# A change to a kernel

A Trainium2 kernel in raw Bass. Each change is traced through the code before it is run; then its result is given, and at the end why.

## The inputs

From the reference program:

~~~python
kernel_name = 'mk_xattn_ffn_d2_seqx_r4_33d37f'
~~~

The reference program's inputs, by name, type and shape:

~~~text
x: float32 [8, 256, 256]
ctx_1024: float32 [8, 256, 256]
L0_xattn_ln1_w: float32 [256]
L0_xattn_ln1_b: float32 [256]
L0_xattn_ln2_w: float32 [256]
L0_xattn_ln2_b: float32 [256]
L0_xattn_Wq: float32 [256, 1024]
L0_xattn_Wkv: float32 [256, 2048]
L0_xattn_Wo: float32 [1024, 256]
L0_ffn_w_router: float32 [16, 256]
L0_ffn_gate_up_proj: float32 [16, 256, 1024]
L0_ffn_down_proj: float32 [16, 512, 256]
L0_ffn_w_gate: float32 [512, 256]
L0_ffn_w_up: float32 [512, 256]
L0_ffn_w_down: float32 [256, 512]
L1_xattn_Wq: float32 [256, 256]
L1_xattn_bq: float32 [256]
L1_xattn_Wk: float32 [256, 256]
L1_xattn_bk: float32 [256]
L1_xattn_Wv: float32 [256, 256]
L1_xattn_bv: float32 [256]
L1_xattn_Wo: float32 [256, 256]
L1_xattn_bo: float32 [256]
L1_ffn_gate_w: float32 [8, 256]
L1_ffn_w_gate: float32 [8, 1024, 256]
L1_ffn_w_up: float32 [8, 1024, 256]
L1_ffn_w_down: float32 [8, 256, 1024]
~~~

## The kernel

This version passes the check below. Parts that the changes do not touch are left out, as marked.

~~~python
import math
from contextlib import ExitStack
import concourse.bass as bass
from concourse import mybir
F32 = mybir.dt.float32
F32R = mybir.dt.float32r
BF16 = mybir.dt.bfloat16
I32 = mybir.dt.int32
U32 = mybir.dt.uint32
ALU = mybir.AluOpType
ACT = mybir.ActivationFunctionType
AX = mybir.AxisListType
P = 128
EPS = 1e-5
# ... lines 15 to 18 left out
        self.eng, self.sem, self.n = eng, sem, 0
# ... lines 20 to 26 left out
def wait(eng, sem, value):
    if not isinstance(value, int) or value > 0:
        eng.wait_ge(sem, value)
# ... lines 30 to 42 left out
def attend_latents(nc, g, io):
    NB, S, D, KC = g.NB, g.S, g.D, g.KC
    N = 2 * S
    NC = N // P
    DH = 64
    PAIRS, GROUPS = 8, 4
    INNER = PAIRS * P
    QSCALE = 1.0 / DH ** 0.5
    with ExitStack() as ctx:
        def sb(name, shape, dt=F32):
            return ctx.enter_context(nc.sbuf_tensor(name, shape, dt))
        def psum(name, shape):
            return ctx.enter_context(nc.psum_tensor(name, shape, F32))
        def sem(name):
            return ctx.enter_context(nc.semaphore(name))
        ctx_in, lat, xn = sb("a_ctx_in", [P, 2, D]), sb("a_lat", [P, 2, D]), sb("a_xn", [P, 4, D])
        stats, mv, rstd = sb("a_stats", [P, 6, 6]), sb("a_mv", [P, 6, 2]), sb("a_rstd", [P, 6])
        var, tmp, guess = sb("a_var", [P, 4]), sb("a_tmp", [P, 4]), sb("a_guess", [P, 4], I32)
        affine, zeros = sb("a_affine", [P, 4, KC]), sb("a_zeros", [P, D])
        full = sb("a_full", [P, KC, N])
# ... lines 63 to 69 stand in the diff
        q_hh = [sb(f"a_q_hh{i}", [P, 2, S], F32R) for i in range(2)]
        q_l = [sb(f"a_q_l{i}", [P, 2, S], F32R) for i in range(2)]
        halves = [slice(0, DH), slice(DH, P)]
# ... lines 73 to 78 stand in the diff
        o_h, o_l = sb("a_o_h", [P, PAIRS, S], F32R), sb("a_o_l", [P, PAIRS, S], F32R)
        scores = [psum(f"a_s{i}", [P, N]) for i in range(2)]
        turned_p = [psum(f"a_t{i}", [P, NC, P]) for i in range(2)]
        out_p, k_p, v_p = psum("a_out_p", [P, 2, S]), psum("a_k_p", [P, N]), psum("a_v_p", [P, 2, 2 * P])
        q_p = psum("a_q_p", [P, N])
        loaded, const_in, zeroed, stored = sem("a_loaded"), sem("a_const_in"), sem("a_zeroed"), sem("a_stored")
        w_in = [sem(f"a_w_in{i}") for i in range(2)]
        wh_set, w_ready, ident_set, chain = sem("a_wh_set"), sem("a_w_ready"), sem("a_ident_set"), sem("a_chain")
        normed, inputs_turned, filled = sem("a_normed"), sem("a_inputs_turned"), sem("a_filled")
# ... lines 88 to 94 left out
        y_done, added = sem("a_y_done"), sem("a_added")
# ... lines 96 to 105 left out
        with nc.Block() as block:
            @block.sync
            def _(sp):
# ... lines 109 to 133 left out
                for i in range(2, PIECES + OUT_PIECES):
                    load_piece(i)
# ... lines 136 to 144 stand in the diff
                    pool.wait_ge(kvh_set, KC * b + kc + 1)
                    pool.tensor_tensor(kvT_l[bp][:, kc, :], full[:, kc, :], kvT_h[bp][:, kc, :],
                                       ALU.subtract).then_inc(kvl_set, 1)
# ... lines 148 to 163 left out
                def step(b, bp, first, last):
                    for r in range(PAIRS):
                        if r in (5, 6) and last < 2:
                            low_kv(b + 1, 1 - bp, r - 5)
                        if r >= 2:
                            low_o(b, r - 2)
                        elif not first:
                            low_o(b - 1, PAIRS + r - 2)
# ... lines 172 to 226 left out
                def turn(b, r, j):
                    s = PAIRS * b + r
                    pe.wait_ge(exp_set, 4 * s + j + 1)
                    wait(pe, odd_set if j % 2 else even_set, 2 * s + j // 2)
                    for c in range(NC):
                        ins = pe.transpose(turned_p[j % 2][:, c, :], probs[j][:, c * P:(c + 1) * P], g.ident[:, :])
                    ins.then_inc(t_done, 1)
# ... lines 234 to 397 left out
                high_o(NB - 1, PAIRS - 1)
# ... lines 399 to 405 stand in the diff
                    link(dve.tensor_scalar(guess[:, 0:n], guess[:, 0:n], -1, 0x5f3759df, ALU.mult, ALU.add))
                def newton(n, src, dst, half):
# ... lines 408 to 457 left out
                def fill(b, kc):
                    dve.wait_ge(inputs_turned, KC * b + kc + 1)
                    wait(dve, kvl_set, KC * (b - 1) + kc + 1)
                    for which in range(2):
                        at = slice(which * S, (which + 1) * S)
# ... lines 463 to 468 stand in the diff
                        ins = dve.scalar_tensor_tensor(q_l[r % 2][half, h, :], q_p[half, 0:S], QSCALE,
                                                       q_hh[r % 2][half, h, :], ALU.mult, ALU.subtract)
# ... lines 471 to 491 left out
                def set_out(b, r):
# ... lines 493 to 496 left out
                    dve.wait_ge(invT_set, s + 1)
                    dve.tensor_tensor(o_full[r % 4][:, :], out_p[:, 0, :], inverse_T[:, :], ALU.mult).then_inc(o_set, 1)
                def add(b):
                    dve.wait_ge(y_done, b + 1)
                    rows = g.x[:, bass.ds(2 * b, 2), :]
# ... lines 502 to 509 stand in the diff
                        if prev:
# ... lines 511 to 540 left out
                batches(dve, NB, step)
                invert(NB - 1, PAIRS - 1)
# ... lines 543 to 548 stand in the diff
            return [ctx.enter_context(nc.sbuf_tensor(f"{name}_{what}{i}", shape, dt)) for i in range(2)]
        def sem(what):
            return ctx.enter_context(nc.semaphore(f"{name}_{what}"))
        self.g = g
        NT = g.NT
        def of_tiles(what, shape):
            return ctx.enter_context(nc.sbuf_tensor(f"{name}_{what}", shape, F32))
        self.stats, self.mv = of_tiles("stats", [P, NT, 6]), of_tiles("mv", [P, NT, 2])
        self.std, self.rstd, self.tmp = of_tiles("std", [P, NT]), of_tiles("rstd", [P, NT]), of_tiles("tmp", [P, NT])
        self.xn = sb("xn", [P, 2, g.D], F32)
        self.full = sb("full", [P, g.KC, g.S], F32)
        self.have_var, self.have_std, self.normed = sem("have_var"), sem("have_std"), sem("normed")
        self.turned, self.filled = sem("turned"), sem("filled")
        self.high, self.low, self.chain = sem("high"), sem("low"), sem("chain")
# ... lines 563 to 572 left out
    def root(self, act):
        act.wait_ge(self.have_var, 1)
        act.activation(self.std[:, :], self.mv[:, :, 1], ACT.Sqrt, bias=self.g.eps[:, 0:1]).then_inc(self.have_std, 1)
    def apply(self, dve, b, par):
        wait(dve, self.turned, b - 1)
        for t in range(2):
            ins = dve.tensor_scalar(self.xn[par][:, t, :], self.g.x[:, bass.ds(2 * b + t, 1), :],
                                    self.mv[:, bass.ds(2 * b + t, 1), 0:1], self.rstd[:, bass.ds(2 * b + t, 1)],
                                    ALU.subtract, ALU.mult)
        ins.then_inc(self.normed, 1)
    def turn(self, pe, b, par):
        pe.wait_ge(self.normed, b + 1)
        wait(pe, self.filled, b - 1)
        for kc in range(self.g.KC):
            for t in range(2):
                ins = pe.transpose(self.ps[par][:, kc, t * P:(t + 1) * P],
                                   self.xn[par][:, t, kc * P:(kc + 1) * P], self.g.ident[:, :])
        ins.then_inc(self.turned, 1)
    def fill(self, dve, b, par):
        dve.wait_ge(self.turned, b + 1)
        dve.tensor_copy(self.full[par][:, :, :], self.ps[par][:, :, :]).then_inc(self.filled, 1)
    def take_high(self, act, b, par):
        act.wait_ge(self.filled, b + 1)
        act.activation(self.g.xT_h[:, :, bass.ds(b * self.g.S, self.g.S)], self.full[par][:, :, :],
                       ACT.Copy).then_inc(self.high, 1)
    def take_low(self, pool, b, par):
        at = bass.ds(b * self.g.S, self.g.S)
        pool.wait_ge(self.high, b + 1)
        pool.tensor_tensor(self.g.xT_l[:, :, at], self.full[par][:, :, :], self.g.xT_h[:, :, at],
                           ALU.subtract).then_inc(self.low, 1)
def batches(eng, NB, step):
    def body(i, first, last):
# ... lines 605 to 693 stand in the diff
            return ctx.enter_context(nc.sbuf_tensor(name, shape, dt))
        def psum(name, shape):
            return ctx.enter_context(nc.psum_tensor(name, shape, F32))
        def sem(name):
            return ctx.enter_context(nc.semaphore(name))
        top, score = sb("r_top", [P, NT]), sb("r_score", [P, NT])
        order, first = sb("r_order", [P, E]), sb("r_first", [P, NT])
        hot, hot_b = sb("r_hot", [P, NT, E]), sb("r_hot_b", [P, NT, E], BF16)
        before_w, ones_w = sb("r_before_w", [P, P], BF16), sb("r_ones_w", [P, P], BF16)
        within, sums = sb("r_within", [P, NT, E]), [sb(f"r_sums{i}", [P, NT, E]) for i in range(2)]
# ... lines 704 to 712 left out
        rows, rowsT = [sb(f"e_rows{i}", [P, D]) for i in range(AHEAD)], [sb(f"e_rowsT{i}", [P, KC, P]) for i in range(2)]
        w_in, w_out = [sb(f"e_w_in{i}", [P, KC, 2 * F]) for i in range(AHEAD)], [sb(f"e_w_out{i}", [P, FC, D]) for i in range(AHEAD)]
        e_silu, e_hidden = [sb(f"e_silu{i}", [P, FC, P]) for i in range(2)], [sb(f"e_hidden{i}", [P, FC, P]) for i in range(2)]
        result = [sb(f"e_result{i}", [P, D]) for i in range(2)]
        stats, mv = sb("g_stats", [P, TILES, 6]), sb("g_mv", [P, TILES, 2])
# ... lines 718 to 731 stand in the diff
        high, low, summed, added = sem("s_high"), sem("s_low"), sem("s_summed"), sem("s_added")
# ... lines 733 to 737 left out
        stored = [sem(f"e_stored{i}") for i in range(2)]
        routed = [sem(f"g_routed{i}") for i in range(GROUPS)]
        rstd_set, normed = sem("g_rstd_set"), sem("g_normed")
        turned, xh_set, xl_set = sem("g_turned"), sem("g_xh_set"), sem("g_xl_set")
        raw_in, raw_set, wh_set, wl_set = sem("g_raw_in"), sem("g_raw_set"), sem("g_wh_set"), sem("g_wl_set")
# ... lines 743 to 746 left out
        with nc.Block() as block:
            @block.sync
            def _(sp):
                def load_weights(j):
# ... lines 751 to 753 left out
                    sp.dma_start(w_in[q][:, :, :], in_dram[:, bass.ds(expert, 1), :, :]).then_inc(w_in_in[q], 16)
                    wait(sp, e_summed, j - AHEAD + 1)
                    sp.dma_start(w_out[q][:, :, :], out_dram[:, bass.ds(expert, 1), :, :]).then_inc(w_out_in[q], 16)
# ... lines 757 to 764 stand in the diff
                sp.dma_start(g.bias_o[:, :], io["L1_xattn_bo"].partition_broadcast(P)).then_inc(raw_in, 16)
                sp.wait_ge(blocks_set, 1)
                load_weights(0)
                sp.wait_ge(hidden_set, FC * EARLY - 4)
# ... lines 769 to 772 left out
                sp.wait_ge(hidden_set, FC * EARLY)
                load_weights(2)
                for j in range(AHEAD, BLOCKS):
                    load_rows(j)
# ... lines 777 to 782 stand in the diff
                          allow_small_or_imprecise_dtypes=True).then_inc(const_set, 1)
# ... lines 784 to 788 left out
                for t in range(NT):
                    pool.wait_ge(scaled, t + 1)
                    pool.indirect_dma_start(g.rows_in[:, :], bass.IndirectOffsetOnAxis(ap=g.row_of[:, t:t + 1], axis=0),
# ... lines 792 to 798 stand in the diff
                for par in range(2):
                    pool.wait_ge(stored[par], 16 * len(range(par, BLOCKS, 2)))
                for t in range(NT):
                    if t < TILES * EARLY:
                        pool.wait_ge(added, t // TILES + 1)
# ... lines 804 to 809 left out
            def _(pe):
# ... lines 811 to 819 left out
                def down(grp):
                    pe.wait_ge(low, FC * (grp + 1))
                    wait(pe, added, grp)
                    passes = [(h, w, c) for c in range(FC)
                              for h, w in ((hid_h, sw_h), (hid_h, sw_l), (hid_l, sw_h))]
                    for t in range(TILES):
                        for k, (h, w, c) in enumerate(passes):
# ... lines 827 to 837 stand in the diff
                    pe.wait_ge(hot_set, 1)
# ... lines 839 to 861 left out
                def turn_sums(b):
                    pe.wait_ge(normed, b + 1)
                    wait(pe, xl_set, b - 1)
                    for kc in range(KC):
                        for t in range(2):
# ... lines 867 to 875 stand in the diff
                turn_rows(0)
# ... lines 877 to 886 left out
                contract(BLOCKS - 1)
# ... lines 888 to 894 stand in the diff
            @block.scalar
            def _(act):
# ... lines 897 to 904 left out
                def weigh_rows(tiles):
                    for t in tiles:
                        act.activation(g.xn[:, t, :], g.xn[:, t, :], ACT.Copy, scale=score[:, t:t + 1]).then_inc(scaled, 1)
# ... lines 908 to 911 left out
                def apply(b):
# ... lines 913 to 915 left out
                    for t in range(2):
                        i = b % 2 * 2 + t
                        ins = act.activation(xn[b % 2][:, t, :], g.x[:, 2 * b + t, :], ACT.Identity,
                                             bias=shift[grp % 2][:, i:i + 1], scale=rstd[grp % 2][:, i:i + 1])
                    ins.then_inc(normed, 1)
# ... lines 921 to 941 stand in the diff
                    act.activation(e_silu[j % 2][:, :, :], gate_ps[j % 2][:, :].rearrange("p (c t) -> p c t", t=P),
# ... lines 943 to 956 left out
            def _(dve):
# ... lines 958 to 960 left out
                def along(ap, n):
                    return ap.unsqueeze(2).to_broadcast([P, ap.shape[-1], n])
                def running(bufs, at, n):
                    src, k = 0, 1
                    while k < n:
# ... lines 966 to 968 left out
                        src, k = 1 - src, 2 * k
                    return bufs[src]
# ... lines 971 to 979 stand in the diff
                        link(dve.tensor_tensor(hot[:, :, :], hot[:, :, :], along(first[:, :], E), ALU.is_equal))
                        dve.tensor_copy(hot_b[:, :, :], hot[:, :, :]).then_inc(hot_set, 1)
# ... lines 982 to 1004 left out
                    elif part == 4:
# ... lines 1006 to 1008 left out
# ... lines 1009 to 1017 stand in the diff
                    dve.tensor_tensor(hidden[n % 2][:, :], up_ps[n % 2][:, :], silu[n % 2][:, :], ALU.mult).then_inc(hidden_set, 1)
# ... lines 1019 to 1024 stand in the diff
                        dve.wait_ge(routed[grp], 16 * TILES)
                    for i in range(2):
                        at = slice(grp * TILES + 2 * i, grp * TILES + 2 * i + 2)
                        ins = dve.tensor_tensor(g.x[:, at, :], g.x[:, at, :], sum_ps[i][:, :, :], ALU.add)
                    ins.then_inc(added, 1)
# ... lines 1030 to 1033 left out
                def normalise(grp):
# ... lines 1035 to 1049 left out
                    for _ in range(3):
# ... lines 1051 to 1054 left out
                        src = dst
                    dve.scalar_tensor_tensor(shift[grp % 2][:, :], mv[:, :, 0], -1.0, dst, ALU.mult, ALU.mult).then_inc(rstd_set, 1)
                def low_x(b):
# ... lines 1058 to 1069 stand in the diff
                add(EARLY - 1)
# ... lines 1071 to 1085 left out
                for b in range(NB):
                    low_x(b)
                    grp = b // 2 + 2
                    if b % 2 and grp < GROUPS:
                        if grp == GROUPS - 1:
                            add(grp)
                        normalise(grp)
def attend_context(nc, g, io):
    NB, S, D, KC = g.NB, g.S, g.D, g.KC
    HEADS, DH, PAD = 16, 16, 32
    FOUR, STEPS, PER = 4, 8, P // DH
    with ExitStack() as ctx:
        def sb(name, shape, dt=F32):
            return ctx.enter_context(nc.sbuf_tensor(name, shape, dt))
        def psum(name, shape):
            return ctx.enter_context(nc.psum_tensor(name, shape, F32))
        def sem(name):
            return ctx.enter_context(nc.semaphore(name))
# ... lines 1104 to 1123 left out
        ctx_in, zeroed, chain, mask_set = sem("h_ctx_in"), sem("h_zeroed"), sem("h_chain"), sem("h_mask_set")
# ... lines 1125 to 1131 left out
        y_done, added, biased = sem("h_y_done"), sem("h_added"), sem("h_biased")
# ... lines 1133 to 1135 left out
            def _(sp):
                for b in range(NB):
                    wait(sp, ctxl_set, b)
                    sp.dma_start(ctx_raw[:, :, :], ctx_dram[:, :, b * S:(b + 1) * S]).then_inc(ctx_in, 16)
# ... lines 1140 to 1421 left out
    NB, S, KC, E = g.NB, g.S, g.KC, g.E2
    with ExitStack() as ctx:
        def sem(name):
            return ctx.enter_context(nc.semaphore(name))
        gate = ctx.enter_context(nc.sbuf_tensor("k_gate", [P, KC, E], F32))
        logit_ps = [ctx.enter_context(nc.psum_tensor(f"k_logit{i}", [P, 2, E], F32)) for i in range(2)]
        gate_in, logit_done, logit_set, kept = sem("k_gate_in"), sem("k_logit_done"), sem("k_logit_set"), sem("k_kept")
        stored = sem("k_stored")
        norm = Norm(ctx, nc, g, "k")
# ... lines 1431 to 1433 left out
            def _(sp):
                sp.dma_start(gate[:, :, :], io["L1_ffn_gate_w_T"].rearrange("(c p) e -> p c e", p=P)).then_inc(gate_in, 16)
                sp.dma_start(io["out"].rearrange("b (t p) d -> p (b t) d", p=P), g.x[:, :, :]).then_inc(stored, 16)
                for b in range(NB):
                    sp.wait_ge(kept, b + 1)
                    sp.dma_start(xn_rows[:, b, :, :], g.xn[:, 2 * b:2 * b + 2, :]).then_inc(stored, 16)
                sp.wait_ge(stored, 16 * NB + 16)
            @block.scalar
            def _(act):
                def take_logits(b, par):
                    act.wait_ge(logit_done, b + 1)
                    act.activation(g.logits2[:, :, bass.ds(b, 1), :].rearrange("p t b e -> p t (b e)"),
                                   logit_ps[par][:, :, :], ACT.Copy).then_inc(logit_set, 1)
                def step(b, par, first, last):
                    act.wait_ge(norm.normed, b + 1)
                    act.activation(g.xn[:, bass.ds(2 * b, 2), :], norm.xn[par][:, :, :], ACT.Copy).then_inc(kept, 1)
                    if not first:
                        take_logits(b - 1, 1 - par)
                norm.root(act)
                batches(act, NB, step)
                take_logits(NB - 1, 1)
# ... lines 1455 to 1464 left out
                def step(b, par, first, last):
                    norm.turn(pe, b, par)
                    if not first:
                        route(b - 1, 1 - par)
# ... lines 1469 to 1474 left out
                def fill(b, par):
                    wait(dve, logit_done, b - 1)
                    norm.fill(dve, b, par)
                def step(b, par, first, last):
                    wait(dve, kept, b - 1)
                    norm.apply(dve, b, par)
                    if not first:
                        fill(b - 1, 1 - par)
# ... lines 1483 to 1503 left out
    NB, S, D, KC, E, SLOTS = g.NB, g.S, g.D, g.KC, g.E2, g.SLOTS
    ROWS = NB * E
    CHUNKS = g.I // P
    N = NB * SLOTS
# ... lines 1508 to 1511 left out
        def sb(name, shape, dt=F32):
            return ctx.enter_context(nc.sbuf_tensor(name, shape, dt))
        def psum(name, shape):
            return ctx.enter_context(nc.psum_tensor(name, shape, F32))
        def sem(name):
            return ctx.enter_context(nc.semaphore(name))
# ... lines 1518 to 1527 left out
        rows = sb("n_rows", [P, TILES, D])
        xin_h, xin_l = [sb(f"n_xin_h{i}", [P, KC, N], F32R) for i in range(2)], [sb(f"n_xin_l{i}", [P, KC, N], F32R) for i in range(2)]
        raw = [sb(f"n_raw{i}", [P, W]) for i in range(RAWS)]
# ... lines 1531 to 1536 left out
        sum_ps = [psum(f"n_sum{i}", [P, 2, D]) for i in range(TILES // 2)]
# ... lines 1538 to 1541 left out
        listed, chain = sem("t_listed"), sem("t_chain")
        raw_in = [sem(f"n_raw_in{i}") for i in range(RAWS)]
        wh_set, wl_set, gated, upped = sem("n_wh_set"), sem("n_wl_set"), sem("n_gated"), sem("n_upped")
        silu_set, hidden_set, high, low = sem("n_silu_set"), sem("n_hidden_set"), sem("n_high"), sem("n_low")
# ... lines 1546 to 1550 left out
        def along(ap):
            return ap.unsqueeze(2).to_broadcast([P, 2 * NB, E])
        with nc.Block() as block:
            @block.sync
            def _(sp):
                for c in range(E * CHUNKS):
                    wait(sp, wl_set, c - RAWS + 1)
                    sp.dma_start(raw[c % RAWS][:, :], io["L1_ffn_w"][c // CHUNKS, c % CHUNKS, :, :]
                                 ).then_inc(raw_in[c % RAWS], 16)
# ... lines 1560 to 1596 left out
                def high_w(c):
                    act.wait_ge(raw_in[c % RAWS], 16 * (c // RAWS + 1))
                    wait(act, downed, c - RAWS + 1)
                    act.activation(w_h[c % RAWS][:, :], raw[c % RAWS][:, :], ACT.Copy).then_inc(wh_set, 1)
# ... lines 1601 to 1742 left out
        def _(sp):
            for first, last in runs:
                sp.sem_clear(range(first, last + 1))
def program(nc, io):
    g = Shared()
    g.NB, g.S, g.D = io["x"].shape
    g.KC, g.NT = g.D // P, g.NB * g.S // P
    g.E, _, two_f = io["L0_ffn_gate_up_proj"].shape
    g.F = two_f // 2
    g.BLOCKS = g.NT + g.E - 1
    g.E2, chunks = io["L1_ffn_w"].shape[:2]
    g.I, g.SLOTS = chunks * P, g.S // g.E2 * 2
# ... lines 1755 to 1757 left out
    with ExitStack() as whole:
        def keep(ctx, name, shape, dt=F32):
            return ctx.enter_context(nc.sbuf_tensor(name, shape, dt))
        g.x = keep(whole, "x", [P, g.NT, g.D])
# ... lines 1762 to 1770 stand in the diff
            g.w_l = [keep(ctx, f"w2_l{i}", [P, g.KC, g.D], F32R) for i in range(3)]
            g.out_h = keep(ctx, "out2_h", [P, g.KC, g.D], F32R)
            g.out_l = keep(ctx, "out2_l", [P, g.KC, g.D], F32R)
            g.bias_q, g.bias_k = keep(ctx, "bias_q", [P, g.KC]), keep(ctx, "bias_k", [P, g.KC])
# ... lines 1775 to 1786 stand in the diff
            clear_semaphores(nc)
# ... lines 1788 to 1813 left out
    down = a["L1_ffn_w_down"].reshape(e, d, i // P, P).transpose(0, 2, 3, 1)
# ... lines 1815 to 1822 left out
    arrays, io = {}, {}
    for name, a in lay_out(inputs).items():
        arrays[f"in_{name}"] = a
        io[name] = nc.dram_tensor(f"in_{name}", a.shape, mybir.dt.from_np(a.dtype), kind="ExternalInput").ap()
# ... lines 1827 to 1829 left out
~~~

## The check

Each version is built for the chip and then run in the instruction-level simulator with its race detector on. The run must end, and the outputs must be finite and agree with the reference within bounds. A version can fail by a data race, a semaphore race, a deadlock, NaN or inf, wrong values, a read of memory that it has not written, or a refusal by the build. The simulator fills memory that was never written with NaN and refuses most reads of bytes that still belong to an earlier tile.

## Change 1, to the kernel above

~~~diff
--- before.py
+++ after.py
@@ -63,7 +63,7 @@
         kvT_h = [sb(f"a_kvT_h{i}", [P, KC, N], F32R) for i in range(2)]
         kvT_l = [sb(f"a_kvT_l{i}", [P, KC, N], F32R) for i in range(2)]
         PIECES, OUT_PIECES = GROUPS, 2
-        raw = [sb(f"a_raw{i}", [P, 3 * KC * N // 2]) for i in range(2)]
+        raw = g.spare
         w_h, w_l = sb("a_w_h", [P, 3, KC, INNER], F32R), sb("a_w_l", [P, 3, KC, INNER], F32R)
         out_h, out_l = sb("a_out_h", [P, PAIRS, D], F32R), sb("a_out_l", [P, PAIRS, D], F32R)
         k_hl = [[sb(f"a_k_hl{i}{h}", [P, N], F32R) for h in range(2)] for i in range(2)]
@@ -73,6 +73,8 @@
         v = [sb(f"a_v{i}", [P, NC, 2 * P]) for i in range(2)]
         probs = [sb(f"a_p{i}", [P, N]) for i in range(4)]
         probsT = [[sb(f"a_pT{i}{h}", [P, NC, S]) for h in range(2)] for i in range(2)]
+        next_stats, next_mv = sb("a_next_stats", [P, 2, 6]), sb("a_next_mv", [P, 2, 2])
+        next_var, next_tmp, next_guess = sb("a_next_var", [P, 2]), sb("a_next_tmp", [P, 2]), sb("a_next_guess", [P, 2], I32)
         negmax, total, inverse = sb("a_negmax", [P, 4]), sb("a_total", [P, 2, 2, 2]), sb("a_inverse", [P, 2, 2, 2])
         inverses = [sb(f"a_inverses{i}", [P, 2, 2, DH]) for i in range(2)]
         inverse_T, o_full = sb("a_inverse_T", [P, S]), [sb(f"a_o{i}", [P, S]) for i in range(4)]
@@ -136,9 +138,15 @@
                 sp.wait_ge(zeroed, 3)
                 sp.dma_start(g.rows_in.rearrange("(j p) d -> p j d", p=P),
                              zeros[:, :].unsqueeze(1).to_broadcast([P, g.BLOCKS, D])).then_inc(stored, 16)
+                sp.wait_ge(w_ready, PIECES + OUT_PIECES)
+                for i, (w, name) in enumerate(zip(g.shared_raw, ("gate", "up"))):
+                    sp.dma_start(w, io[f"L0_ffn_w_{name}_T"].rearrange("(c p) n -> p c n", p=P)).then_inc(stored, 16)
+                down_dram = io["L0_ffn_w_down_T"].rearrange("(i c p) n -> p i c n", i=2, p=P)
+                for i, w in enumerate(g.shared_raw[2:]):
+                    sp.dma_start(w, down_dram[:, i]).then_inc(stored, 16)
                 with sp.Fori(2, NB) as b:
                     load(b)
-                sp.wait_ge(stored, 16)
+                sp.wait_ge(stored, 16 * 5)
             @block.gpsimd
             def _(pool):
                 def low_kv(b, bp, kc):
@@ -399,7 +407,7 @@
             @block.vector
             def _(dve):
                 link = Chain(dve, chain)
-                PARTS = 19
+                PARTS, MEASURES = 19, 9
                 def seed_root(n):
                     link(dve.tensor_scalar(var[:, 0:n], mv[:, 0:4, 1] if n == 4 else mv[:, 4:6, 1], EPS, None, ALU.add))
                     link(dve.tensor_scalar(guess[:, 0:n], var[:, 0:n].bitcast(I32), 1, None, ALU.logical_shift_right))
@@ -463,6 +471,32 @@
                         ins = dve.tensor_scalar(full[:, kc, at], q_p[:, at], affine[:, 2 * which, kc:kc + 1],
                                                 affine[:, 2 * which + 1, kc:kc + 1], ALU.mult, ALU.add)
                     ins.then_inc(filled, 1)
+                def measure(b, part):
+                    at = bass.ds(2 * b, 2)
+                    rstd_of = g.rstd[:, at]
+                    if part == 0:
+                        dve.wait_ge(added, b + 1)
+                        link(dve.tensor_copy(lat[:, :, :], g.x[:, at, :]))
+                        for t in range(2):
+                            ins = dve.bn_stats(next_stats[:, t, :], lat[:, t, :])
+                        link(ins)
+                    elif part == 1:
+                        for t in range(2):
+                            ins = dve.bn_aggr(next_mv[:, t, :], next_stats[:, t, :])
+                        link(ins)
+                        dve.tensor_copy(g.mean[:, at], next_mv[:, :, 0])
+                        link(dve.tensor_scalar(next_var[:, :], next_mv[:, :, 1], EPS, None, ALU.add))
+                    elif part == 2:
+                        link(dve.tensor_scalar(next_guess[:, :], next_var[:, :].bitcast(I32), 1, None, ALU.logical_shift_right))
+                        link(dve.tensor_scalar(next_guess[:, :], next_guess[:, :], -1, 0x5f3759df, ALU.mult, ALU.add))
+                    else:
+                        src = next_guess[:, :].bitcast(F32) if part < 5 else rstd_of
+                        if part % 2:
+                            link(dve.tensor_tensor(next_tmp[:, :], src, src, ALU.mult))
+                            link(dve.tensor_tensor(next_tmp[:, :], next_tmp[:, :], next_var[:, :], ALU.mult))
+                        else:
+                            link(dve.tensor_scalar(next_tmp[:, :], next_tmp[:, :], -0.5, 1.5, ALU.mult, ALU.add))
+                            link(dve.tensor_tensor(rstd_of, src, next_tmp[:, :], ALU.mult))
                 def low_q(b, r):
                     dve.wait_ge(qh_set, PAIRS * b + r + 1)
                     for h, half in enumerate(halves):
@@ -502,8 +536,11 @@
                     dve.tensor_tensor(rows, rows, q_p[:, :].rearrange("p (t d) -> p t d", t=2), ALU.add).then_inc(added, 1)
                 def step(b, bp, first, last):
                     def between(r, j):
-                        if last < 2 and 4 * r + j < PARTS:
-                            prepare(b + 1, 4 * r + j)
+                        if 4 * r + j < PARTS:
+                            if last < 2:
+                                prepare(b + 1, 4 * r + j)
+                        elif not first and 4 * r + j < PARTS + MEASURES:
+                            measure(b - 1, 4 * r + j - PARTS)
                     for r in range(PAIRS):
                         prev, nxt = before(b, r, first), after(b, r, bp, last)
                         maximum(b, r, 0)
@@ -543,6 +580,8 @@
                 set_odd(NB - 1, PAIRS - 1, 3)
                 set_out(NB - 1, PAIRS - 1)
                 add(NB - 1)
+                for part in range(MEASURES):
+                    measure(NB - 1, part)
 class Norm:
     def __init__(self, ctx, nc, g, name):
         def sb(what, shape, dt):
@@ -605,89 +644,13 @@
         step(2 * i, 0, first, 1 if last else 0)
         step(2 * i + 1, 1, False, 2 if last else 0)
     unrolled(eng, NB // 2, body)
-def norm_and_route(nc, g, io):
-    NB, KC, E = g.NB, g.KC, g.E
-    with ExitStack() as ctx:
-        def sem(name):
-            return ctx.enter_context(nc.semaphore(name))
-        router = ctx.enter_context(nc.sbuf_tensor("c_router", [P, KC, E], F32))
-        logit_ps = [ctx.enter_context(nc.psum_tensor(f"c_logit{i}", [P, 2, E], F32)) for i in range(2)]
-        r_in, logit_done, logit_set, kept = sem("c_r_in"), sem("c_logit_done"), sem("c_logit_set"), sem("c_kept")
-        raw = [ctx.enter_context(nc.sbuf_tensor(f"c_raw{i}", w.shape, F32)) for i, w in enumerate(g.shared_h)]
-        raw_in, wh_set, wl_set = [sem(f"c_raw_in{i}") for i in range(3)], sem("c_wh_set"), sem("c_wl_set")
-        norm = Norm(ctx, nc, g, "c")
-        with nc.Block() as block:
-            @block.sync
-            def _(sp):
-                for i, name in enumerate(("gate", "up", "down")):
-                    sp.dma_start(raw[i][:, :, :], io[f"L0_ffn_w_{name}_T"].rearrange("(c p) n -> p c n", p=P)).then_inc(raw_in[i], 16)
-                sp.dma_start(router[:, :, :], io["L0_ffn_w_router_T"].rearrange("(c p) e -> p c e", p=P)).then_inc(r_in, 16)
-            @block.gpsimd
-            def _(pool):
-                for i in range(3):
-                    pool.wait_ge(wh_set, i + 1)
-                    pool.tensor_tensor(g.shared_l[i][:, :, :], raw[i][:, :, :], g.shared_h[i][:, :, :], ALU.subtract).then_inc(wl_set, 1)
-                batches(pool, NB, lambda b, par, first, last: norm.take_low(pool, b, par))
-            @block.scalar
-            def _(act):
-                def keep(b, par):
-                    act.wait_ge(norm.normed, b + 1)
-                    act.activation(g.xn[:, bass.ds(2 * b, 2), :], norm.xn[par][:, :, :], ACT.Copy).then_inc(kept, 1)
-                def take_logits(b, par):
-                    act.wait_ge(logit_done, b + 1)
-                    act.activation(g.logits[:, bass.ds(2 * b, 2), :], logit_ps[par][:, :, :],
-                                   ACT.Copy).then_inc(logit_set, 1)
-                def step(b, par, first, last):
-                    keep(b, par)
-                    if not first:
-                        norm.take_high(act, b - 1, 1 - par)
-                        take_logits(b - 1, 1 - par)
-                for i in range(3):
-                    act.wait_ge(raw_in[i], 16)
-                    act.activation(g.shared_h[i][:, :, :], raw[i][:, :, :], ACT.Copy).then_inc(wh_set, 1)
-                norm.root(act)
-                batches(act, NB, step)
-                norm.take_high(act, NB - 1, 1)
-                take_logits(NB - 1, 1)
-            @block.tensor
-            def _(pe):
-                def route(b, par):
-                    pe.wait_ge(norm.filled, b + 1)
-                    wait(pe, logit_set, b - 1)
-                    for t in range(2):
-                        for kc in range(KC):
-                            ins = pe.matmul(logit_ps[par][:, t, :], norm.full[par][:, kc, t * P:(t + 1) * P],
-                                            router[:, kc, :], start=(kc == 0), stop=(kc == KC - 1))
-                    ins.then_inc(logit_done, 1)
-                def step(b, par, first, last):
-                    norm.turn(pe, b, par)
-                    if not first:
-                        route(b - 1, 1 - par)
-                pe.wait_ge(r_in, 16)
-                batches(pe, NB, step)
-                route(NB - 1, 1)
-            @block.vector
-            def _(dve):
-                link = Chain(dve, norm.chain)
-                def fill(b, par):
-                    wait(dve, norm.low, b - 1)
-                    wait(dve, logit_done, b - 1)
-                    norm.fill(dve, b, par)
-                def step(b, par, first, last):
-                    wait(dve, kept, b - 1)
-                    norm.apply(dve, b, par)
-                    if not first:
-                        fill(b - 1, 1 - par)
-                norm.moments(dve, link)
-                batches(dve, NB, step)
-                fill(NB - 1, 1)
 def run_mixture(nc, g, io):
     NB, S, NT, E, D, KC, F, BLOCKS = g.NB, g.S, g.NT, g.E, g.D, g.KC, g.F, g.BLOCKS
     FC = F // P
     N = 512
     TILES = N // P
     GROUPS = NT // TILES
-    EARLY = 3
+    EARLY = 4
     AHEAD = 3
     with ExitStack() as ctx:
         def sb(name, shape, dt=F32):
@@ -718,14 +681,20 @@
         var, tmp, guess = sb("g_var", [P, TILES]), sb("g_tmp", [P, TILES]), sb("g_guess", [P, TILES], I32)
         rstd, shift = [sb(f"g_rstd{i}", [P, TILES]) for i in range(2)], [sb(f"g_shift{i}", [P, TILES]) for i in range(2)]
         xn = [sb(f"g_xn{i}", [P, 2, D]) for i in range(2)]
-        raw = [sb(f"g_raw{i}", [P, KC, D]) for i in range(4)]
+        raw = [w[:, i * KC * D:(i + 1) * KC * D].rearrange("p (c n) -> p c n", c=KC) for w in g.spare for i in range(2)]
+        router, router_h, router_l = (sb(f"r_router{i}", [P, KC, E], dt) for i, dt in enumerate((F32, F32R, F32R)))
+        SPLITS = [(g.shared_h[i][:, :, :], g.shared_l[i][:, :, :], g.shared_raw[i]) for i in range(2)]
+        SPLITS += [(g.shared_h[2][:, 2 * i:2 * i + 2, :], g.shared_l[2][:, 2 * i:2 * i + 2, :], g.shared_raw[2 + i]) for i in range(2)]
         splits = [(g.w_h[i], g.w_l[i]) for i in range(3)] + [(g.out_h, g.out_l)]
         gate_ps, up_ps = [psum(f"m_gate{i}", [P, N]) for i in range(2)], [psum(f"m_up{i}", [P, N]) for i in range(2)]
         sum_ps = [psum(f"m_sum{i}", [P, 2, D]) for i in range(2)]
         small = [psum(f"m_small{i}", [P, KC, S]) for i in range(2)]
         count_ps, total_ps = (small[0][:, i, :].rearrange("p (t e) -> p t e", e=E) for i in range(2))
+        logits = sum_ps[1][:, 0, :].rearrange("p (t e) -> p t e", e=E)
         rowsT_ps, result_ps = small[0][:, :, 0:P], small[1][:, 0, :]
         const_set, ones_set, hot_set, counted = sem("r_const_set"), sem("r_ones_set"), sem("r_hot_set"), sem("r_counted")
+        r_in, sh_set, sl_set, rh_set, rl_set = sem("r_in"), sem("s_sh_set"), sem("s_sl_set"), sem("r_rh_set"), sem("r_rl_set")
+        x_normed, x_turned, x_high, x_low, logits_done = sem("x_normed"), sem("x_turned"), sem("x_high"), sem("x_low"), sem("r_logits_done")
         top_set, score_set, scaled = sem("r_top_set"), sem("r_score_set"), sem("r_scaled")
         row_set, blocks_set, scattered, chain = sem("r_row_set"), sem("r_blocks_set"), sem("r_scattered"), sem("r_chain")
         gated, upped, silu_set, hidden_set = sem("s_gated"), sem("s_upped"), sem("s_silu_set"), sem("s_hidden_set")
@@ -757,8 +726,10 @@
                 def load_rows(j):
                     wait(sp, rows_turned, j - AHEAD + 1)
                     sp.dma_start(rows[j % AHEAD][:, :], rows_dram[:, j, :]).then_inc(rows_in[j % AHEAD], 16)
+                sp.dma_start(router[:, :, :], io["L0_ffn_w_router_T"].rearrange("(c p) e -> p c e", p=P)).then_inc(r_in, 16)
+                sp.wait_ge(sl_set, 4)
                 for dst, name in zip(raw, ("Wq", "Wk", "Wv", "Wo")):
-                    sp.dma_start(dst[:, :, :], io[f"L1_xattn_{name}_T"].rearrange("(c p) n -> p c n", p=P)).then_inc(raw_in, 16)
+                    sp.dma_start(dst, io[f"L1_xattn_{name}_T"].rearrange("(c p) n -> p c n", p=P)).then_inc(raw_in, 16)
                 sp.dma_start(g.bias_q[:, :], io["L1_xattn_bq"]).then_inc(raw_in, 16)
                 sp.dma_start(g.bias_k[:, :], io["L1_xattn_bk"]).then_inc(raw_in, 16)
                 sp.dma_start(g.bias_v[:, :], io["L1_xattn_bv"].partition_broadcast(P)).then_inc(raw_in, 16)
@@ -777,6 +748,13 @@
                     load_weights(j)
             @block.gpsimd
             def _(pool):
+                for i in range(len(SPLITS)):
+                    high_w, low_w, raw_w = SPLITS[i]
+                    pool.wait_ge(sh_set, i + 1)
+                    pool.tensor_tensor(low_w, raw_w, high_w, ALU.subtract).then_inc(sl_set, 1)
+                    if i == 1:
+                        pool.wait_ge(rh_set, 1)
+                        pool.tensor_tensor(router_l[:, :, :], router[:, :, :], router_h[:, :, :], ALU.subtract).then_inc(rl_set, 1)
                 pool.iota(order[:, :], [[-1, E]], base=E, channel_multiplier=0,
                           allow_small_or_imprecise_dtypes=True).then_inc(const_set, 1)
                 pool.iota(block_start[:, :], [[P, BLOCKS]], base=0, channel_multiplier=0,
@@ -792,7 +770,7 @@
                                             g.xn[:, t, :], None).then_inc(scattered, 16)
                 for n, (high_w, low_w) in enumerate(splits):
                     pool.wait_ge(wh_set, n + 1)
-                    pool.tensor_tensor(low_w[:, :, :], raw[n][:, :, :], high_w[:, :, :], ALU.subtract).then_inc(wl_set, 1)
+                    pool.tensor_tensor(low_w[:, :, :], raw[n], high_w[:, :, :], ALU.subtract).then_inc(wl_set, 1)
                 for j in range(BLOCKS):
                     pool.wait_ge(result_set, j + 1)
                     pool.dma_start(results_dram[:, j, :], result[j % 2][:, :]).then_inc(stored[j % 2], 16)
@@ -827,11 +805,48 @@
                             ins = pe.matmul(sum_ps[t // 2][:, t % 2, :], h[:, c, t * P:(t + 1) * P], w[2][:, c, :],
                                             start=(k == 0), stop=(k == len(passes) - 1))
                     ins.then_inc(summed, 1)
+                def turn_x(b):
+                    pe.wait_ge(x_normed, b + 1)
+                    wait(pe, x_low, b - 1)
+                    for kc in range(KC):
+                        for t in range(2):
+                            ins = pe.transpose(small[b % 2][:, kc, t * P:(t + 1) * P],
+                                               g.xn[:, 2 * b + t, kc * P:(kc + 1) * P], g.ident[:, :])
+                    ins.then_inc(x_turned, 1)
+                def find_logits(b):
+                    pe.wait_ge(x_low, b + 1)
+                    for t in range(2 * b, 2 * b + 2):
+                        at = slice(t * P, (t + 1) * P)
+                        passes = [(x, w, kc) for kc in range(KC)
+                                  for x, w in ((g.xT_h, router_h), (g.xT_h, router_l), (g.xT_l, router_h))]
+                        for k, (x, w, kc) in enumerate(passes):
+                            ins = pe.matmul(logits[:, t, :], x[:, kc, at], w[:, kc, :], start=(k == 0), stop=(k == len(passes) - 1))
+                    if b == NB - 1:
+                        ins.then_inc(logits_done, 1)
                 def shared(n, first):
                     wait(pe, hidden_set, n - 1)
+                    if n % FC == 0 and n // FC * 2 < NB:
+                        pe.wait_ge(x_low, 2 * (n // FC) + 2)
+                    if n == 0:
+                        pe.wait_ge(sl_set, 1)
                     product(gate_ps[n % 2], 0, n, gated)
+                    if n < NB // 2:
+                        if n == 0:
+                            pe.wait_ge(rl_set, 1)
+                        find_logits(2 * n)
+                        if 2 * n + 2 < NB:
+                            turn_x(2 * n + 2)
+                    if n == 0:
+                        pe.wait_ge(sl_set, 2)
                     product(up_ps[n % 2], 1, n, upped)
+                    if n < NB // 2:
+                        find_logits(2 * n + 1)
+                        if 2 * n + 3 < NB:
+                            turn_x(2 * n + 3)
                     if n % FC == 0 and n > first:
+                        if n == FC:
+                            pe.wait_ge(sl_set, 4)
+                            pe.wait_ge(hot_set, 1)
                         down(n // FC - 1)
                 def count():
                     pe.wait_ge(const_set, 3)
@@ -867,9 +882,11 @@
                             ins = pe.transpose(small[b % 2][:, kc, t * P:(t + 1) * P],
                                                xn[b % 2][:, t, kc * P:(kc + 1) * P], g.ident[:, :])
                     ins.then_inc(turned, 1)
+                turn_x(0)
+                turn_x(1)
                 for n in range(FC * EARLY):
                     shared(n, 0)
-                    if n == 0:
+                    if n == FC:
                         count()
                 down(EARLY - 1)
                 pe.wait_ge(row_set, 1)
@@ -888,7 +905,8 @@
                 pe.wait_ge(e_hidden_set, BLOCKS)
                 for n in range(FC * EARLY, FC * GROUPS):
                     shared(n, FC * EARLY)
-                down(GROUPS - 1)
+                if EARLY < GROUPS:
+                    down(GROUPS - 1)
                 pe.wait_ge(result_set, BLOCKS)
                 for b in range(NB):
                     turn_sums(b)
@@ -921,21 +939,38 @@
                 def high_x(b):
                     act.wait_ge(turned, b + 1)
                     act.activation(g.xT_h[:, :, b * S:(b + 1) * S], small[b % 2][:, :, :], ACT.Copy).then_inc(xh_set, 1)
+                def high_w(i):
+                    act.activation(SPLITS[i][0], SPLITS[i][2], ACT.Copy).then_inc(sh_set, 1)
+                def take_high(b):
+                    act.wait_ge(x_turned, b + 1)
+                    act.activation(g.xT_h[:, :, b * S:(b + 1) * S], small[b % 2][:, :, :], ACT.Copy).then_inc(x_high, 1)
+                high_w(0)
+                act.wait_ge(r_in, 16)
+                act.activation(router_h[:, :, :], router[:, :, :], ACT.Copy).then_inc(rh_set, 1)
+                take_high(0)
+                high_w(1)
+                take_high(1)
+                high_w(2)
+                high_w(3)
                 for n in range(FC * EARLY):
                     silu_of(n)
-                    if n == 0:
+                    if 2 * n + 2 < NB:
+                        take_high(2 * n + 2)
+                    if n == 4:
                         act.wait_ge(top_set, 1)
                         act.activation(score[:, :], top[:, :], ACT.Sigmoid).then_inc(score_set, 1)
                     high_of(n)
-                    if n == 0:
+                    if 2 * n + 3 < NB:
+                        take_high(2 * n + 3)
+                    if n == 4:
                         act.wait_ge(score_set, 1)
-                    if n < 4:
-                        weigh_rows(range(n * NT // 4, (n + 1) * NT // 4))
-                    else:
-                        if n == 4:
+                    if n in range(4, 8):
+                        weigh_rows(range((n - 4) * NT // 4, (n - 3) * NT // 4))
+                    elif n >= 8:
+                        if n == 8:
                             act.wait_ge(raw_set, 1)
-                        if n - 4 < len(splits):
-                            act.activation(splits[n - 4][0][:, :, :], raw[n - 4][:, :, :], ACT.Copy).then_inc(wh_set, 1)
+                        if n - 8 < len(splits):
+                            act.activation(splits[n - 8][0][:, :, :], raw[n - 8], ACT.Copy).then_inc(wh_set, 1)
                 for j in range(BLOCKS):
                     act.wait_ge(e_gated, j + 1)
                     wait(act, e_hidden_set, j - 1)
@@ -971,9 +1006,10 @@
                 upto, end = sums[(NT - 1).bit_length() % 2], ends[(E - 1).bit_length() % 2]
                 def route(part):
                     if part == 0:
-                        dve.tensor_reduce(top[:, :], g.logits[:, :, :], AX.X, ALU.max).then_inc(top_set, 1)
+                        dve.wait_ge(logits_done, 1)
+                        dve.tensor_reduce(top[:, :], logits, AX.X, ALU.max).then_inc(top_set, 1)
                         dve.wait_ge(top_set, 1)
-                        link(dve.tensor_tensor(hot[:, :, :], g.logits[:, :, :], along(top[:, :], E), ALU.is_equal))
+                        link(dve.tensor_tensor(hot[:, :, :], logits, along(top[:, :], E), ALU.is_equal))
                         dve.wait_ge(const_set, 3)
                         link(dve.tensor_tensor(hot[:, :, :], hot[:, :, :], over(order[:, :], NT), ALU.mult))
                         link(dve.tensor_reduce(first[:, :], hot[:, :, :], AX.X, ALU.max))
@@ -1009,9 +1045,22 @@
                         dve.tensor_copy(g.block_expert[:, :], block_f[:, :]).then_inc(blocks_set, 1)
                 def scale_queries():
                     dve.wait_ge(raw_in, 16 * 8)
-                    dve.tensor_scalar(raw[0][:, :, :], raw[0][:, :, :], 1.0 / D ** 0.5, None, ALU.mult)
+                    dve.tensor_scalar(raw[0], raw[0], 1.0 / D ** 0.5, None, ALU.mult)
                     dve.tensor_scalar(g.bias_q[:, :], g.bias_q[:, :], 1.0 / D ** 0.5, None, ALU.mult).then_inc(raw_set, 1)
+                def apply(b):
+                    for t in range(2 * b, 2 * b + 2):
+                        ins = dve.tensor_scalar(g.xn[:, t, :], g.x[:, t, :], g.mean[:, t:t + 1], g.rstd[:, t:t + 1],
+                                                ALU.subtract, ALU.mult)
+                    ins.then_inc(x_normed, 1)
+                def take_low(b):
+                    dve.wait_ge(x_high, b + 1)
+                    at = slice(b * S, (b + 1) * S)
+                    dve.tensor_tensor(g.xT_l[:, :, at], small[b % 2][:, :, :], g.xT_h[:, :, at], ALU.subtract).then_inc(x_low, 1)
                 def shared(n):
+                    if 2 * n + 2 < NB:
+                        take_low(2 * n + 2)
+                        if 2 * n + 4 < NB:
+                            apply(2 * n + 4)
                     dve.wait_ge(silu_set, n + 1)
                     dve.wait_ge(upped, n + 1)
                     wait(dve, low, n - 1)
@@ -1019,6 +1068,10 @@
                     dve.wait_ge(high, n + 1)
                     dve.tensor_tensor(hid_l[:, n % FC, :], hidden[n % 2][:, :], hid_h[:, n % FC, :],
                                       ALU.subtract).then_inc(low, 1)
+                    if 2 * n + 3 < NB:
+                        take_low(2 * n + 3)
+                        if 2 * n + 5 < NB:
+                            apply(2 * n + 5)
                 def add(grp):
                     dve.wait_ge(summed, grp + 1)
                     if grp >= EARLY:
@@ -1058,12 +1111,17 @@
                     dve.wait_ge(xh_set, b + 1)
                     at = slice(b * S, (b + 1) * S)
                     dve.tensor_tensor(g.xT_l[:, :, at], small[b % 2][:, :, :], g.xT_h[:, :, at], ALU.subtract).then_inc(xl_set, 1)
-                route(0)
+                for b in range(2):
+                    apply(b)
+                for b in range(2):
+                    take_low(b)
+                for b in range(2, 4):
+                    apply(b)
                 for n in range(FC * EARLY):
                     shared(n)
-                    if n < 4:
-                        route(n + 1)
-                    elif n == 4:
+                    if n in range(3, 8):
+                        route(n - 3)
+                    elif n == 8:
                         scale_queries()
                     if n % FC == 1 and n > FC:
                         add(n // FC - 1)
@@ -1762,9 +1820,15 @@
         g.ident, g.eps = keep(whole, "ident", [P, P]), keep(whole, "eps", [P, 1])
         g.row_of = keep(whole, "row_of", [P, g.NT], U32)
         g.block_expert = keep(whole, "block_expert", [P, g.BLOCKS], I32)
-        attend_latents(nc, g, io)
-        clear_semaphores(nc)
-        with ExitStack() as ctx:
+        g.mean, g.rstd = keep(whole, "mean", [P, g.NT]), keep(whole, "rstd", [P, g.NT])
+        ctx = ExitStack()
+        with ctx:
+            g.spare = [keep(ctx, f"spare{i}", [P, 3 * g.KC * g.S]) for i in range(2)]
+            half = g.KC * g.F
+            g.shared_raw = [w[:, 0:half].rearrange("p (c n) -> p c n", c=g.KC) for w in g.spare]
+            g.shared_raw += [w[:, half:].rearrange("p (c n) -> p c n", c=2) for w in g.spare]
+            attend_latents(nc, g, io)
+            clear_semaphores(nc)
             g.xT_h = keep(ctx, "xT_h", [P, g.KC, g.NB * g.S], F32R)
             g.xT_l = keep(ctx, "xT_l", [P, g.KC, g.NB * g.S], F32R)
             g.w_h = [keep(ctx, f"w2_h{i}", [P, g.KC, g.D], F32R) for i in range(3)]
@@ -1775,12 +1839,9 @@
             g.bias_v, g.bias_o = keep(ctx, "bias_v", [P, g.D]), keep(ctx, "bias_o", [P, g.D])
             with ExitStack() as inner:
                 g.xn = keep(inner, "xn", [P, g.NT, g.D])
-                g.logits = keep(inner, "logits", [P, g.NT, g.E])
                 shapes = ([P, g.KC, g.F], [P, g.KC, g.F], [P, g.F // P, g.D])
                 g.shared_h = [keep(inner, f"shared_h{i}", shape, F32R) for i, shape in enumerate(shapes)]
                 g.shared_l = [keep(inner, f"shared_l{i}", shape, F32R) for i, shape in enumerate(shapes)]
-                norm_and_route(nc, g, io)
-                clear_semaphores(nc)
                 run_mixture(nc, g, io)
                 clear_semaphores(nc)
             attend_context(nc, g, io)
~~~

### Trace

1. The hunks in order:
- `attend_latents`: `raw = g.spare` (2 × [P, 3·KC·S]); new `next_*` tiles.
- sync: four weight DMAs into `g.shared_raw`, `stored` target 80.
- vector: `MEASURES = 9`, `measure` reads `g.x`, writes `lat`, `g.mean`, `g.rstd`.
- `step`: slots 19 to 27 call `measure(b - 1)`; the last batch is measured after `add`.
- `norm_and_route` removed.
- `run_mixture`: `EARLY` 3 to 4; `raw` views of `g.spare`; router tiles, `SPLITS`, `logits` in `sum_ps[1]`; new semaphores.
- sync, pool: router load, `sl_set` wait, new splits.
- PE: `turn_x`, `find_logits`, waits in `shared`, `count` moved to n == FC, `down(GROUPS - 1)` guarded.
- ACT: `high_w`, `take_high`, later weights.
- DVE: `apply`, `take_low`, `route` moved to n = 3..7.
- `program`: allocations and scopes.

2. Sizes. `scores` is [P, 2·S] in one bank, so S = 256; `q_p` viewed as two rows of D gives D = 256, KC = 2. `SPLITS` takes two chunks of `shared_h[2]` twice, so FC = 4, F = 512. `half` = 1024, and spare has 1536 columns, leaving 512 = 2·256, which matches `c=2`. All logits must be ready before n == FC, with `find_logits(2n)` and `find_logits(2n+1)` in n < NB/2, so NB = 8, NT = 16, E = 16 (NT·E = 256). GROUPS = 4, so EARLY now equals GROUPS.

3. Do the weight DMAs overwrite `g.spare` early? `sp.wait_ge(w_ready, PIECES + OUT_PIECES)` precedes them and counts all six pieces; the increments of `w_ready` are in left-out lines. Completion: one zero DMA plus four makes 5·16 = 80, and `sp.wait_ge(stored, 16 * 5)` meets exactly that. The data has landed before the block ends.

4. Does `measure` disturb `prepare`? `prepare` takes slots 0 to 18, `measure` 19 to 27 of 32, on the same vector queue. Part 0 waits `added` at b' + 1; the place of `add(b - 1)` in the step is left out. Parts 3 to 8 read `next_guess` until part 4 writes `g.rstd`, after which `src` is `rstd_of`; each dependent pair has a `link`. `g.mean` lacks a link, but its reader is in a later block.

5. Can the new start of `run_mixture` lock up? DVE: `apply(0)`, `apply(1)`; PE: `turn_x(0)`, `turn_x(1)`; ACT: `high_w(0)`, router, `take_high(0)`, `high_w(1)`, `take_high(1)`; DVE `take_low(0)`, `take_low(1)`. Pool split 0 needs `sh_set` 1, split 1 needs 2, then `rh_set` 1. PE at n = 0 needs `x_low` 2 and `sl_set` 1, later `rl_set` 1 and `sl_set` 2. Every increment lies ahead of its wait.
At n = 0 ACT runs `silu_of(0)` and then `take_high(2)`, fed by `turn_x(2)`, which waits `x_low` ≥ 1. At n = 2, `turn_x(6)` and `turn_x(7)` finish the set; at n = 3, `find_logits(7)` raises `logits_done`. DVE reaches `route(0)` after `shared(3)`. At n = 4 PE waits `hot_set`, which `route(0)` supplies. No cycle here.

6. Does `logits` collide with `down` in `sum_ps[1]`? `down(0)` follows `pe.wait_ge(hot_set, 1)`. The reads of `logits` are `tensor_reduce` and the `is_equal` op, both before the copy that increments `hot_set`, with links between. The bank is free when `down(0)` writes it. Within the bank the logit groups run one after another, each with `start` at its first matmul; the Trainium skill's PSUM page says `first_mm` clears written bits and not data, so finished columns survive.

7. Does `small[0]` serve `count` safely? `take_low(6)` is issued in DVE `shared(2)`, and `hot_set` comes later on that engine through linked operations; ACT's read is covered by `x_high` 7. `count` at n == FC follows the `hot_set` wait.

8. What does EARLY = GROUPS do to the tails? PE: `range(FC * EARLY, FC * GROUPS)` is range(16, 16), empty; `down(3)` runs once through `down(EARLY - 1)`, and the guarded second call is skipped. DVE: in range(16), `if n % FC == 1 and n > FC: add(n // FC - 1)` gives `add(0)` at 5, `add(1)` at 9, `add(2)` at 13. Then `add(EARLY - 1)` is `add(3)`, `summed` ≥ 4, and `added` becomes 4.
The last DVE loop stands unchanged: `grp = b // 2 + 2`, `if b % 2 and grp < GROUPS:`, `if grp == GROUPS - 1: add(grp)`. At b = 1 grp is 2: `normalise(2)` only. At b = 3 grp is 3: `add(3)` is called again. Formerly, with EARLY = 3, the first call was `add(2)` and this was the only `add(3)`.

9. Is the second `add(3)` harmless? Its wait `summed` ≥ 4 is already met. It performs `g.x[:, at, :] += sum_ps[i]` for tiles 12 to 15 again. No later product writes `sum_ps`, as the remaining PE loop is empty, so the shared expert's contribution goes into group 3 twice. That would give wrong values by itself.

10. Is it also ordered with the pool's traffic? `if grp >= EARLY: dve.wait_ge(routed[grp], 16 * TILES)` is skipped, since 3 < 4. The pool loop has `if t < TILES * EARLY: pool.wait_ge(added, t // TILES + 1)`, so tiles 12 to 15 wait for `added` 4, raised by the first `add(3)`. After that their DMAs add routed results to `g.x`; the DMA lines are left out, but the `routed` wait of TILES increments of 16 before a `g.x` update, and the `added` wait on the other side, show their target.
Before the second `add(3)`, DVE has passed `low_x(0..3)` and normalised the earlier groups; those need the rows of groups 0, 1 and 2. Group 3's rows are needed first by `normalise(3)`, printed after `add(3)`. No printed line makes DVE wait on `routed[3]` in front of it. DMAs for tiles 12 to 15 and the vector read-modify-write of the same bytes are therefore unordered. Completion of group 2's DMAs does not imply group 3's: the DMA page of the Trainium skill says to wait for the earlier DMA's semaphore and warns that an accumulating DMA beside another access of the same bytes loses data.

11. Remaining places: the reload of `raw` waits `sl_set` 4, by which Pool, and ACT before it through `sh_set`, have read all four views. `weigh_rows` rewrites `g.xn` from n = 4 on, after `score_set`, itself after all transposes. These close.

12. Two faults come from one line: the repeated `add(3)`. It doubles a contribution, and it touches `g.x` tiles 12 to 15 while the routed DMAs have nothing to order them against it. A race detector meets the unordered access during the run, before the outputs are compared. The expected failure is a data race, with wrong values as the fallback if a left-out line waits on `routed[3]`.

Verdict before the run: it fails with a data race (chance of passing: 4 in 100).

### Result

The version failed with a data race.

~~~text
RaceCondition: Single-core race (core 0)
READ(x) without proper synchronization with prior op WRITE(x) that updates g_routed3 to 16, but this READ only waited on g_routed3 >= 0. The prior op is SDMA packets on SWDGE queue 0 (qPoolDynamic) engines 0,1,2,3,4,5,6,7,8,9,10,11,12,13,14,15 (#59 on engine 0).
Prior Instruction I-10593 :  PL DMACopy out=[dt.float32@x_set+3072:[[4096, 128], [1, 256]]] in=[dt.float32@rows_out_set:[[256, 3968], [1, 256]], dt.uint32@row_of_set+12:[[16, 128], [1, 1]], R[Pool_last_index_10591]] queue=qPoolDynamic mode=Copy oob_is_err=True cce_op=AluOpType.add single_packet=False ant_dge_precooked=False  update:S[g_routed3]+=16
Current Instruction I-13084 : DVE TensorTensor wait:S[s_summed]>=4 out=[dt.float32@x_set+3072:[[4096, 128], [1, 512]]] in=[dt.float32@x_set+3072:[[4096, 128], [1, 512]], dt.float32@m_sum0_set:[[512, 128], [1, 512]]] op=AluOpType.add 
~~~

## Trying a fix

Steps 8 to 10 found it. Instruction I-13084 is the repeated `add(3)`: its `s_summed` >= 4 is already met, and it reads `x_set+3072` with `g_routed3` >= 0 known. Prior I-10593 is the pool's accumulating DMA at `row_of_set+12`, first tile of group 3. `if grp == GROUPS - 1:` must follow `EARLY`.

~~~diff
--- before.py
+++ after.py
@@ -1146,5 +1146,5 @@
                     grp = b // 2 + 2
                     if b % 2 and grp < GROUPS:
-                        if grp == GROUPS - 1:
+                        if grp >= EARLY:
                             add(grp)
                         normalise(grp)
~~~

With `EARLY` = 4 the late branch never runs, so each group is added once and `added` ends at 4, the largest count the pool's printed waits ask for. The risk is `normalise(3)`: it now needs its own wait on `routed[3]`, likely in its left-out head, because groups 0 to 2 already relied on such a wait under `EARLY` = 3. Values from the split router are also untested, but its printed passes look complete. Chance of passing: 82 in 100.

The patched version passed the check.

The pass confirms that no unordered access to `g.x` is left in the simulator and that the outputs agree with the reference; the patched version was not run on a chip. The patch cures the fault: the late branch never holds at `EARLY` = 4, so the second call is gone and nothing of the change is given up. That `normalise(3)` waits on `routed[3]` by itself was a guess at left-out lines, with which the pass is consistent.

## Why change 1 failed

An accumulating DMA reads its destination and writes it back later, so an access to the same bytes that comes after it must be ordered after that DMA's full completion count; this is on the DMA page of the Trainium skill. Before the change, `EARLY = 3` made the late `add(3)` the only one, and its `grp >= EARLY` test took the `routed` wait. With `EARLY = 4` the call `add(EARLY - 1)` already adds group 3 and lets the pool's DMAs for it start, and the late `add(3)` repeats the addition without that wait, since 3 is less than 4.

On a chip. The DMA page warns that an accumulating DMA beside another access of the same bytes loses data, and the shared sum is added twice in any order (not run).

The trace in hindsight. The verdict was right: the run failed with a data race, as forecast. Steps 8 to 10 decided it. The message also settles step 10's inference about the left-out DMA lines: they accumulate into `g.x`.

Step 9's doubled sum is a second fault from the same call; the patched version lacks it, the second call being gone.

To carry over. When a constant that splits work into early and late groups changes, run every loop and condition that names it or the group count at the new value, checking that each accumulation happens once and is ordered with every DMA on the same bytes.
